# A change to a kernel

A Trainium2 kernel in raw Bass. Each change is traced through the code before it is run; then its result is given, and at the end why.

## The inputs

From the reference program:

~~~python
kernel_name = 'mk_audio_tower_d1_tok_audfeat512_r4_48f5ca'
~~~

The reference program's inputs, by name, type and shape:

~~~text
x: float32 [4, 32, 750]
L0_tok_W_ve: float32 [128, 32]
L0_tok_b_ve: float32 [128]
L0_tok_W_lin: float32 [128, 128]
L0_tok_b_lin: float32 [128]
L0_attn_basis: float32 [128, 128]
L0_attn_shared_q_w: float32 [128, 128]
L0_attn_shared_k_w: float32 [128, 128]
L0_attn_v_coeffs: float32 [128, 128]
L0_attn_o_coeffs: float32 [128, 128]
L0_attn_decay_logits: float32 [4]
L0_attn_out_scale: float32 []
L0_ffn_W1: float32 [128, 128]
L0_ffn_b1: float32 [128]
L0_ffn_W2: float32 [128, 128]
L0_ffn_b2: float32 [128]
~~~

## The kernel

This version passes the check below. Parts that the changes do not touch are left out, as marked.

~~~python
from contextlib import ExitStack
import concourse.bass as bass
from concourse import mybir
F32 = mybir.dt.float32
F32R = mybir.dt.float32r
ALU = mybir.AluOpType
ACT = mybir.ActivationFunctionType
B, CH, T = 4, 32, 750
D = 128
H, HD = 4, 32
C = 125
NC = T // C
W4 = B * C
STK = 3 * CH + 2
LATE = (NC - 2) * C
MID, TAIL = T // 2 + 1, T - C
ALPHA = 0.1
EPS_LN = 1e-5
EPS_L2 = 1e-12
ONE = 180.0
NBUF = 3
ROWS = ((0, 112), (112, C))
WARM = 8
GR = 96
assert NC * C == T and B * CH == 128 and H * HD == D
def build(nc, x, w_tok, w_att, w_base, w_ffn, out):
    with ExitStack() as ctx:
        def sb(name, shape, dt=F32):
            return ctx.enter_context(nc.sbuf_tensor(name, shape, dt))
        def sem(name):
            return ctx.enter_context(nc.semaphore(name))
        IC = sb("ident_and_centring", [D, 2, D])
# ... lines 33 to 35 left out
        WT = sb("w_tok", [D, D + CH + 3])
        lin_T, VE = WT[:, 0:D], WT[:, D:D + CH + 2]
        BL = WT[:, D + CH + 2:D + CH + 3]
        WA = sb("w_att", [D, 2 * D + H + 3])
        wqk, lg_col, lg_row = WA[:, 0:2 * D], WA[:, 2 * D:2 * D + 1], WA[0:C, 2 * D + 1:2 * D + 1 + H]
        b1_col, osc = WA[:, 2 * D + 1 + H:2 * D + 2 + H], WA[:, 2 * D + 2 + H:2 * D + 3 + H]
        WB = sb("w_base", [D, 3 * D])
        vc_T, oc_T, basis_T = WB[:, 0:D], WB[:, D:2 * D], WB[:, 2 * D:3 * D]
        WF = sb("w_ffn", [D, 3 * D])
# ... lines 45 to 47 left out
        wqk_c = sb("wqk_c", [D, 2 * D])
        proj_T = sb("proj_T", [D, 3, STK])
        v_w = sb("v_w", [D, D])
        w1_T = sb("w1_T", [D, D])
        o_T = sb("o_T", [D, D])
        w_stk = sb("w_stk", [STK, 4 * D], F32R)
        LOW = slice(2 * CH, 3 * CH + 1)
        Q0, K0, V0, H0 = 0, D, 2 * D, 3 * D
# ... lines 56 to 65 left out
        before = sb("before", [C, C])
# ... lines 67 to 80 left out
        z = sb("z", [D, T])
        z_hi = sb("z_hi", [D, T + 2], F32R)
        z_lo = sb("z_lo", [D, T + 2], F32R)
        z_stk = sb("z_stk", [STK, NC, B, C], F32R)
        quad = sb("quad", [D, 3, T])
        ss_row = sb("ss_row", [GR, T])
        squares = sb("squares", [C, 3, NC * B])
        nrm = sb("nrm", [C, 3, NC * B])
        rec = sb("rec", [C, 3, NC * B])
        sc_v = sb("sc_v", [C, NC * B])
        minus_half = sb("minus_half", [C, B])
        def bufs(name, shape):
            return [sb(f"{name}{n}", shape) for n in range(NBUF)]
# ... lines 94 to 112 left out
        s_ps, kra_ps = (ctx.enter_context(nc.psum_tensor(n, [128, 2048], F32)) for n in ("s_ps", "kra_ps"))
        s0_ps, s1_ps, s2_ps, s3_ps = (s_ps[:, n * 512:(n + 1) * 512] for n in range(4))
        k0_ps, k1_ps, r_ps, a_ps = (kra_ps[:, n * 512:(n + 1) * 512] for n in range(4))
        k_ps = kra_ps[:, 0:1024]
        sc_ps = [s0_ps, s1_ps, s2_ps, s3_ps]
        st_ps = k0_ps[:, 0:B * HD]
        gram3 = a_ps[:, 0:3 * (CH + 1)].rearrange("p (a b) -> p a b", a=3)
        x_tail, x_head, x_mid, tok_in, att_in, base_in, ffn_in_d = (
            sem(n) for n in ("x_tail", "x_head", "x_mid", "tok_in", "att_in", "base_in", "ffn_in_d"))
        pool_c, ident_ok, centre_ok, tril_ok, ones_ok, half_ok, before_ok, zone_ok, one_ok, zero_ok, floor_ok = (
            sem(n) for n in ("pool_c", "ident_ok", "centre_ok", "tril_ok", "ones_ok",
                             "half_ok", "before_ok", "zone_ok", "one_ok", "zero_ok", "floor_ok"))
        warm_ok = sem("warm_ok")
        table_ok, exp_ok, dec_u, dec_ok, pow_ok, dmask_ok, keypow_ps, keypow_ok = (
            sem(n) for n in ("table_ok", "exp_ok", "dec_u", "dec_ok", "pow_ok", "dmask_ok", "keypow_ps",
                             "keypow_ok"))
        proj_ps, proj_ok, wqkc_ps, wqkc_ok, projc_ps, projc_ok, qkrep_ps, qkbias_ps, qkbias_ok, qkT_ps, qkT_ok = (
            sem(n) for n in ("proj_ps", "proj_ok", "wqkc_ps", "wqkc_ok", "projc_ps", "projc_ok", "qkrep_ps",
                             "qkbias_ps", "qkbias_ok", "qkT_ps", "qkT_ok"))
        mix_ps, vw_ok, oT_ok, w1_ps, w1_ok, whi_ok, wlo_ok, stack_ps, stkhi_ok, wstk_ok, gram_ps, gramc_ok = (
            sem(n) for n in ("mix_ps", "vw_ok", "oT_ok", "w1_ps", "w1_ok", "whi_ok", "wlo_ok", "stack_ps", "stkhi_ok",
                             "wstk_ok", "gram_ps", "gramc_ok"))
        keep_ok, x10_ok, diff_ok, fwd_ok, bwd_ok, part_ok, rest_ok, z0_ok, z1_ok, z_rest = (
            sem(n) for n in ("keep_ok", "x10_ok", "diff_ok", "fwd_ok", "bwd_ok", "part_ok", "rest_ok", "z0_ok",
                             "z1_ok", "z_rest"))
        pad_ok, hi0_ok, hi1_ok, lo0_ok, lo1_ok, zhi_ok, zlo_ok, zstk0_d, zstk_d = (
            sem(n) for n in ("pad_ok", "hi0_ok", "hi1_ok", "lo0_ok", "lo1_ok", "zhi_ok", "zlo_ok", "zstk0_d", "zstk_d"))
        quad_ps, gz_ok, late_ok, ss_ps, ss_ok, sst_ps, norm_ok, root_ok, scale_ok, stat_v = (
            sem(n) for n in ("quad_ps", "gz_ok", "late_ok", "ss_ps", "ss_ok", "sst_ps", "norm_ok", "root_ok", "scale_ok",
                             "stat_v"))
        (q_s, k_s, qT_ok, kT_ok, kv_s, kd_ok, vs_ok, h_s, h_ok, score_s, prob_ok, qd_ok, rT_s, rT_ok, st_s, st_ok,
         at_s, h2_ok, bn_ok, mv_ok, ve2_ok, rstd2_ok, xn_ok, xn5_ok, xT_s, xT_ok, f1_s, gT_ok, h2b_ok, f2_s, y_ok) = (
            sem(n) for n in ("q_s", "k_s", "qT_ok", "kT_ok", "kv_s", "kd_ok", "vs_ok", "h_s", "h_ok", "score_s",
                             "prob_ok", "qd_ok", "rT_s", "rT_ok", "st_s", "st_ok", "at_s", "h2_ok", "bn_ok",
                             "mv_ok", "ve2_ok", "rstd2_ok", "xn_ok", "xn5_ok", "xT_s", "xT_ok", "f1_s", "gT_ok",
                             "h2b_ok", "f2_s", "y_ok"))
        out_ok = [sem(f"out_ok{n}") for n in range(NBUF)]
        LAST = NC - 1
        GROUPS = [(NC - 2, NC), (0, NC - 2)]
        SLOT = [2, 0, 1]
        def flat(tile):
            return tile.rearrange("p b f -> p (b f)")
        def by_bank(banks, n):
            return banks[:, :].rearrange("p (b w) -> p b w", b=B)[:, :, n * (C + 1):n * (C + 1) + C]
        def batches(part):
            return (0, B) if part is None else (part * B // 2, (part + 1) * B // 2)
        def done(i, part=None):
            return i + 1 + (part or 0)
        def turned_sums(group):
            return r_ps[0:C, 0:2 * GR] if group == 0 else k1_ps[0:C, 0:4 * GR]
        def sum_bank(group):
            return (r_ps, s1_ps)[group]
        def h_bank(i):
            return k1_ps if i == LAST else a_ps
        def form_bank(piece):
            return (k0_ps[:, 0:2 * C], k0_ps[:, 2 * C:4 * C], k1_ps[:, 0:2 * C],
                    s0_ps[:, 0:LATE], s1_ps[:, 0:LATE], s0_ps[:, 0:LATE])[piece]
        def att_bank(part):
            return k0_ps if part == 1 else a_ps
        def turn_bank(i, part):
            if part is not None:
                return (s0_ps, k1_ps)[part]
            return {LAST - 2: s0_ps, LAST - 1: s3_ps}.get(i, r_ps)
        def f1_bank(i, part):
            if part is not None:
                return (r_ps, s0_ps)[part]
            return s1_ps if i >= LAST - 2 else s0_ps
        def f2_bank(i, part):
            if part is not None:
                return (s3_ps, k0_ps)[part]
            return s2_ps if i >= LAST - 2 else s1_ps
        block = ctx.enter_context(nc.Block())
        @block.sync
        def _(sp):
            sp.dma_start(xt[:, TAIL:T + 1], x[:, TAIL:T + 1]).then_inc(x_tail, 16)
            sp.dma_start(xt[:, 0:MID], x[:, 0:MID]).then_inc(x_head, 16)
            sp.dma_start(xt[:, MID:TAIL], x[:, MID:TAIL]).then_inc(x_mid, 16)
            sp.dma_start(WB[:, :], w_base).then_inc(base_in, 16)
            sp.dma_start(WF[:, :], w_ffn).then_inc(ffn_in_d, 16)
            def stack(part, src, c0, c1, landed):
                for b in range(B):
                    sp.dma_start(z_stk[part * CH:(part + 1) * CH, c0:c1, b, :].bitcast(F32),
                                 src[b * CH:(b + 1) * CH, c0 * C:c1 * C].bitcast(F32)
                                 .rearrange("p (c t) -> p c t", t=C)).then_inc(landed, 16)
            sp.wait_ge(hi0_ok, 1)
            sp.wait_ge(hi1_ok, 1)
            stack(0, z_hi, NC - 2, NC, zstk0_d)
            stack(2, z_hi, NC - 2, NC, zstk0_d)
            sp.wait_ge(lo0_ok, 1)
            sp.wait_ge(lo1_ok, 1)
            stack(1, z_lo, NC - 2, NC, zstk0_d)
            sp.wait_ge(zhi_ok, 1)
            stack(0, z_hi, 0, NC - 2, zstk_d)
            stack(2, z_hi, 0, NC - 2, zstk_d)
            sp.wait_ge(zlo_ok, 1)
            stack(1, z_lo, 0, NC - 2, zstk_d)
            for i in range(LAST):
                c = LAST - i
                sp.wait_ge(y_ok, i + 1)
                for r0, r1 in ROWS:
                    sp.dma_start(out[r0:r1, c, :, :],
                                 y[i % NBUF][r0:r1, :, :]).then_inc(out_ok[i % NBUF], 16)
            for part, b0 in enumerate((0, B // 2)):
                sp.wait_ge(y_ok, NC + part)
                r0, r1 = ROWS[0]
                sp.dma_start(out[r0:r1, 0, b0:b0 + B // 2, :],
                             y[LAST % NBUF][r0:r1, b0:b0 + B // 2, :]).then_inc(out_ok[LAST % NBUF], 16)
            for n in range(NBUF):
                sp.wait_ge(out_ok[n], 32 * (NC // NBUF + (n == LAST % NBUF)))
        @block.gpsimd
        def _(pool):
            pool.memset(ident, 0.0).then_inc(pool_c, 1)
            pool.wait_ge(pool_c, 1)
            pool.affine_select(out=ident, in_=ident, compare_op=ALU.not_equal, fill=1.0, base=0,
# ... lines 227 to 233 left out
            pool.wait_ge(half_ok, 1)
            for words in (z_hi, z_lo):
                pool.memset(words[:, T:T + 2].bitcast(F32), 0.0).then_inc(pad_ok, 1)
            pool.wait_ge(pad_ok, 2)
            rest = slice(0, LATE)
            pool.wait_ge(x10_ok, 1)
# ... lines 240 to 245 left out
            pool.wait_ge(tril_ok, 2)
            pool.memset(z_stk[3 * CH:STK, :, :, :].bitcast(F32), ONE).then_inc(zone_ok, 1)
            pool.wait_ge(zone_ok, 1)
            pool.wait_ge(fwd_ok, 2)
# ... lines 250 to 254 left out
            def quads(piece):
                group, a = divmod(piece, 3)
                t0, t1 = GROUPS[group][0] * C, GROUPS[group][1] * C
                pool.wait_ge(gz_ok, piece + 1)
                if group == 0:
                    pool.wait_ge(z0_ok, 1)
                    pool.wait_ge(z1_ok, 1)
                pool.tensor_tensor(quad[:, a, t0:t1], gram_z[piece % 3][:, 0:t1 - t0], z[:, t0:t1], ALU.mult)\
                    .then_inc(late_ok, 1)
            for piece in range(3):
                quads(piece)
            pool.wait_ge(zhi_ok, 1)
            pool.tensor_tensor(z_lo[:, rest], z[:, rest], z_hi[:, rest].bitcast(F32), ALU.subtract).then_inc(zlo_ok, 1)
            def distance(i):
                n = i % NBUF
                pool.wait_ge(qT_ok, i + 1)
                pool.wait_ge(pow_ok, 1)
                if i > NBUF:
                    pool.wait_ge(rT_s, i - NBUF + 1)
                pool.tensor_tensor(q_dec[n][:, :, :], qT[n][:, :, :],
                                   qry_pow.unsqueeze(1).broadcast_to([D, B, C]), ALU.mult).then_inc(qd_ok, 1)
            def rsqrt(i, part=None):
                n, (b0, b1) = i % NBUF, batches(part)
                pool.wait_ge(half_ok, 1)
                pool.wait_ge(mv_ok, B * i + b1)
                pool.tensor_scalar(ve2[n][:, b0:b1], mv[n][:, b0:b1, 1], EPS_LN, None, ALU.add).then_inc(ve2_ok, 1)
                pool.wait_ge(ve2_ok, done(i, part))
                if i >= NBUF:
                    pool.wait_ge(xn_ok, B * (i - NBUF + 1))
                pool.tensor_tensor(rstd2[n][:, b0:b1], ve2[n][:, b0:b1], minus_half[:, b0:b1], ALU.pow)\
                    .then_inc(rstd2_ok, 1)
            def add_b2(i, part=None):
                n, (b0, b1) = i % NBUF, batches(part)
                pool.wait_ge(ffn_in_d, 16)
                pool.wait_ge(h2_ok, B * i + b1)
                if i >= NBUF:
                    pool.wait_ge(y_ok, i - NBUF + 1)
                pool.tensor_tensor(h2_b[n][:, b0:b1, :], h2[n][:, b0:b1, :],
                                   b2_row.unsqueeze(1).broadcast_to([C, b1 - b0, D]), ALU.add)\
                    .then_inc(h2b_ok, 1)
# ... lines 295 to 311 left out
        def _(act):
# ... lines 313 to 321 left out
            act.activation(proj[:, 0:B * CH].rearrange("p (n c) -> p n c", n=B),
                           a_ps[:, 0:CH].unsqueeze(1).broadcast_to([D, B, CH]), ACT.Copy).then_inc(proj_ok, 1)
            act.wait_ge(wqkc_ps, 1)
            act.activation(wqk_c[:, :], r_ps[:, 0:2 * D], ACT.Copy).then_inc(wqkc_ok, 1)
            act.wait_ge(x_head, 16)
            act.wait_ge(x_mid, 16)
            act.activation(x10[:, :], xt[:, 0:LATE + 1], ACT.Copy, scale=10.0).then_inc(x10_ok, 1)
            def high_words(j):
                span = slice((LAST - j) * C, (NC - j) * C)
                act.wait_ge((z0_ok, z1_ok)[j], 1)
                act.activation(z_hi[:, span], z[:, span], ACT.Copy).then_inc((hi0_ok, hi1_ok)[j], 1)
            act.wait_ge(qkrep_ps, 1)
            act.activation(w_hi[:, :], k0_ps[:, 0:2 * D], ACT.Copy).then_inc(whi_ok, 1)
            high_words(0)
            act.wait_ge(projc_ps, 1)
            act.activation(proj_T[:, 0, :], k1_ps[:, 0:STK], ACT.Copy).then_inc(projc_ok, 1)
            act.wait_ge(qkbias_ps, 1)
            act.activation(qk_bias[:, :], r_ps[:, 2 * D:2 * D + 2], ACT.Copy, scale=ONE).then_inc(qkbias_ok, 1)
            high_words(1)
            act.wait_ge(mix_ps, 1)
            act.activation(v_w[:, :], a_ps[:, 0:D], ACT.Copy).then_inc(vw_ok, 1)
            act.activation(o_T[:, :], a_ps[:, D:2 * D], ACT.Copy, scale=osc).then_inc(oT_ok, 1)
            act.wait_ge(qkT_ps, 1)
            act.activation(proj_T[:, 1:3, :].rearrange("p a b -> p (a b)"), r_ps[:, 0:2 * STK], ACT.Copy)\
                .then_inc(qkT_ok, 1)
            def early_queries(j):
                act.wait_ge(q_s, j + 1)
                act.wait_ge(k_s, j + 1)
                act.wait_ge(qkbias_ok, 1)
                act.activation(qT[j][:, :, :], by_bank((s_ps, kra_ps)[j], 0), ACT.Identity, bias=qk_bias[:, 0:1])\
                    .then_inc(qT_ok, 1)
            def early_keys(j):
                act.wait_ge(k_s, j + 1)
                act.wait_ge(qkbias_ok, 1)
                act.activation(kT[j][:, :, :], by_bank((s_ps, kra_ps)[j], 1), ACT.Identity, bias=qk_bias[:, 1:2])\
                    .then_inc(kT_ok, 1)
            def q_out(i):
                act.wait_ge(q_s, i + 1)
                if i >= NBUF:
                    act.wait_ge(qd_ok, i - NBUF)
                    act.wait_ge(score_s, H * (i - NBUF + 1))
                act.activation(flat(qT[i % NBUF][:, :, :]), s2_ps[:, 0:W4], ACT.Copy).then_inc(qT_ok, 1)
            def k_out(i):
                act.wait_ge(k_s, i + 1)
                if i >= NBUF:
                    act.wait_ge(score_s, H * (i - NBUF + 1))
                act.activation(flat(kT[i % NBUF][:, :, :]), s3_ps[:, 0:W4], ACT.Copy).then_inc(kT_ok, 1)
            def h_out(i):
                act.wait_ge(h_s, i + 1)
                if i >= NBUF:
                    act.wait_ge(h2_ok, B * (i - NBUF + 1))
                act.activation(flat(h_tok[i % NBUF][:, :, :]), h_bank(i)[0:C, :], ACT.Copy, scale=1.0 / ONE).then_inc(h_ok, 1)
            def r_out(i, part=None):
                b0, b1 = batches(part)
                act.wait_ge(rT_s, i + 1)
                if i >= NBUF:
                    act.wait_ge(at_s, i - NBUF + 1)
                act.activation(flat(rT[i % NBUF][:, b0:b1, :]), r_ps[:, b0 * C:b1 * C], ACT.Copy).then_inc(rT_ok, 1)
            def normed(i):
                n = i % NBUF
                act.wait_ge(rstd2_ok, i + 1)
                act.wait_ge(h2_ok, B * (i + 1))
                if i >= NBUF:
                    act.wait_ge(xT_s, i - NBUF + 1)
                for b in range(B):
                    act.activation(xn[n][:, b, :], h2[n][:, b, :], ACT.Copy, scale=rstd2[n][:, b:b + 1])\
                        .then_inc(xn_ok, 1)
            def ffn_in(i, part=None):
                n, (b0, b1) = i % NBUF, batches(part)
                act.wait_ge(xT_s, done(i, part))
                if i >= NBUF:
                    act.wait_ge(f1_s, i - NBUF + 1)
                act.activation(flat(xT[n][:, b0:b1, :]), turn_bank(i, part)[:, b0 * C:b1 * C], ACT.Copy)\
                    .then_inc(xT_ok, 1)
            def ffn_gelu(i, part=None):
                n, (b0, b1) = i % NBUF, batches(part)
                act.wait_ge(f1_s, done(i, part))
                if i >= NBUF:
                    act.wait_ge(f2_s, i - NBUF + 1)
                act.activation(flat(gT[n][:, b0:b1, :]), f1_bank(i, part)[:, b0 * C:b1 * C], ACT.Gelu,
                               bias=b1_col).then_inc(gT_ok, 1)
            def sums_out(group):
                t0, t1 = GROUPS[group][0] * C, GROUPS[group][1] * C
                act.wait_ge(ss_ps, group + 1)
                act.activation(ss_row[:, t0:t1], sum_bank(group)[0:GR, 0:t1 - t0], ACT.Identity, bias=gram_c[:, 0:1])\
                    .then_inc(ss_ok, 1)
            def roots(group):
                cols = slice(GROUPS[group][0] * B, GROUPS[group][1] * B)
                act.wait_ge(norm_ok, group + 1)
                act.activation(nrm[:, :, cols], squares[:, :, cols], ACT.Sqrt).then_inc(root_ok, 1)
            def gram_out(piece):
                group, a = divmod(piece, 3)
                n = (GROUPS[group][1] - GROUPS[group][0]) * C
                act.wait_ge(quad_ps, max(piece + 1, 2))
                if piece >= 3:
                    act.wait_ge(late_ok, piece - 2)
                act.activation(gram_z[piece % 3][:, 0:n], form_bank(piece), ACT.Identity,
                               bias=gram_lin[:, a:a + 1]).then_inc(gz_ok, 1)
            for j in range(2):
                early_queries(j)
                early_keys(j)
            act.wait_ge(gram_ps, 1)
            act.activation(gram[:, :, :], gram3[:, :, 0:CH], ACT.Copy).then_inc(gramc_ok, 1)
            act.activation(gram_lin[:, :], gram3[:, :, CH], ACT.Copy, scale=2.0 * ONE).then_inc(gramc_ok, 1)
            act.activation(gram_c[2 * CH:GR, :], a_ps[2 * CH:GR, D:D + 1], ACT.Copy,
                           bias=EPS_LN * ONE * ONE, scale=ONE * ONE / D).then_inc(gramc_ok, 1)
            act.activation(gram_c[0:2 * CH, :], a_ps[0:2 * CH, D:D + 1], ACT.Copy, scale=ONE * ONE)\
                .then_inc(gramc_ok, 1)
            act.wait_ge(stack_ps, 1)
            act.activation(w_stk[:, :], r_ps[0:STK, :], ACT.Copy).then_inc(stkhi_ok, 1)
            for piece in range(3):
                gram_out(piece)
            act.wait_ge(z_rest, 1)
            act.activation(z_hi[:, 0:LATE], z[:, 0:LATE], ACT.Copy).then_inc(zhi_ok, 1)
            act.activation(table_in[:, :], keep[:, 0:1], ACT.Sqrt).then_inc(table_ok, 1)
            sums_out(0)
            act.wait_ge(keypow_ps, 1)
            act.wait_ge(w1_ps, 1)
            act.activation(key_pow[:, :], a_ps[0:C, 0:D], ACT.Copy).then_inc(keypow_ok, 1)
            act.activation(w1_T[:, :], a_ps[:, D:2 * D], ACT.Copy).then_inc(w1_ok, 1)
            gram_out(3)
            roots(0)
            gram_out(4)
            h_out(0)
            r_out(0)
            gram_out(5)
            sums_out(1)
            r_out(1)
            h_out(1)
            q_out(2)
            k_out(2)
            roots(1)
            act.activation(table_in[:, :], keep[:, 0:1], ACT.Gelu).then_inc(table_ok, 1)
            for i in range(2, LAST):
                normed(i - 2)
                ffn_in(i - 2)
                h_out(i)
                ffn_gelu(i - 2)
                q_out(i + 1)
# ... lines 461 to 475 left out
            for part, b0 in enumerate((0, B // 2)):
                act.wait_ge(y_ok, NC + part)
                r0, r1 = ROWS[1]
                act.dma_start(out[r0:r1, 0, b0:b0 + B // 2, :],
                              y[LAST % NBUF][r0:r1, b0:b0 + B // 2, :]).then_inc(out_ok[LAST % NBUF], 16)
        @block.vector
        def _(dve):
# ... lines 483 to 499 left out
            def backward(t0, t1, keeps, init):
                span = slice(t1 - 1, t0 - 1 if t0 else None, -1)
                dve.tensor_tensor_scan(bwd[:, span], keeps, xt[:, span], init, ALU.mult, ALU.add).then_inc(bwd_ok, 1)
            def differences(t0, t1):
                dve.tensor_tensor(xd[:, t0:t1], xt[:, t0 + 1:t1 + 1], xt[:, t0:t1], ALU.subtract).then_inc(diff_ok, 1)
            def parts(t0, t1, count):
                dve.wait_ge(diff_ok, count)
                dve.wait_ge(bwd_ok, count)
                dve.scalar_tensor_tensor(out=part_z[:, t0:t1], in0=xd[:, t0:t1], scalar=10.0, in1=bwd[:, t0:t1],
                                         op0=ALU.mult, op1=ALU.add).then_inc(part_ok, 1)
            def channels(t0, t1, count, landed):
                dve.wait_ge(part_ok, count)
                dve.wait_ge(fwd_ok, 2)
                dve.tensor_tensor(z[:, t0:t1], part_z[:, t0:t1], fwd[:, t0:t1], ALU.subtract).then_inc(landed, 1)
            dve.wait_ge(x_tail, 16)
            dve.wait_ge(keep_ok, 5)
# ... lines 516 to 529 left out
            def low_words(j):
                span = slice((LAST - j) * C, (NC - j) * C)
                dve.wait_ge((hi0_ok, hi1_ok)[j], 1)
                dve.tensor_tensor(z_lo[:, span], z[:, span], z_hi[:, span].bitcast(F32), ALU.subtract)\
                    .then_inc((lo0_ok, lo1_ok)[j], 1)
            dve.wait_ge(whi_ok, 1)
            dve.tensor_tensor(w_lo[:, :], k0_ps[:, 0:2 * D], w_hi[:, :].bitcast(F32), ALU.subtract).then_inc(wlo_ok, 1)
# ... lines 537 to 549 left out
            def decay(h):
                dve.tensor_tensor_scan(dmask[:, h, ::-1], dec_row[:, 2, h:h + 1].broadcast_to([C, C]),
                                       before[:, ::-1], 0.0, ALU.mult, ALU.add).then_inc(dmask_ok, 1)
            def squared(group):
                c0, c1 = GROUPS[group]
                dve.wait_ge(sst_ps, group + 1)
                dve.wait_ge(floor_ok, 2)
                dve.tensor_tensor(squares[:, :, c0 * B:c1 * B].rearrange("p a (c b) -> p a c b", b=B),
                                  turned_sums(group).rearrange("p (c a x) -> p a c x", a=3, x=CH)[:, :, :, 0:B],
                                  floor_c[:, :].unsqueeze(2).unsqueeze(3).broadcast_to([C, 3, c1 - c0, B]), ALU.max)\
                    .then_inc(norm_ok, 1)
            def scales(group):
                k, cols = 2 * group, slice(GROUPS[group][0] * B, GROUPS[group][1] * B)
                n = cols.stop - cols.start
                dve.wait_ge(root_ok, group + 1)
                dve.scalar_tensor_tensor(out=nrm[:, 0:2, cols], in0=nrm[:, 2:3, cols].broadcast_to([C, 2, n]),
                                         scalar=EPS_L2, in1=nrm[:, 0:2, cols], op0=ALU.mult, op1=ALU.max)\
                    .then_inc(stat_v, 1)
                dve.wait_ge(stat_v, k + 1)
                dve.reciprocal(rec[:, :, cols], nrm[:, :, cols]).then_inc(stat_v, 1)
                dve.wait_ge(stat_v, k + 2)
                dve.tensor_tensor(sc_v[:, cols], rec[:, 1, cols], rec[:, 2, cols], ALU.mult).then_inc(scale_ok, 1)
            kv = k_ps[0:C, :].rearrange("p (b f) -> p b f", b=B)
            def probs(i, h):
                if i == 0:
                    dve.wait_ge(dmask_ok, h + 1)
                if h == 0 and i >= 2:
                    dve.wait_ge(rT_s, i - 1)
                dve.wait_ge(score_s, H * i + h + 1)
                dve.tensor_tensor(prob[i % 2][:, h, :, :],
                                  sc_ps[h][0:C, 0:W4].rearrange("p (b t) -> p b t", b=B),
                                  dmask[:, h, :].unsqueeze(1).broadcast_to([C, B, C]), ALU.mult)\
                    .then_inc(prob_ok, 1)
            def keys(i):
                n = i % NBUF
                dve.wait_ge(kv_s, i + 1)
                if i == 0:
                    dve.wait_ge(keypow_ok, 1)
                if i >= NBUF:
                    dve.wait_ge(st_s, i - NBUF + 1)
                dve.tensor_tensor(k_dec[n][:, :, :], kv[:, :, 0:D],
                                  key_pow[:, :].unsqueeze(1).broadcast_to([C, B, D]), ALU.mult).then_inc(kd_ok, 1)
            def values(i):
                n, c = i % NBUF, LAST - i
                dve.wait_ge(kv_s, i + 1)
                dve.wait_ge(scale_ok, 1 if i < 2 else 2)
                if i >= NBUF:
                    dve.wait_ge(rT_s, i - NBUF + 1)
                    dve.wait_ge(st_s, i - NBUF + 1)
                v = kv[:, :, D:2 * D] if i < LAST else k0_ps[0:C, :].rearrange("p (b f) -> p b f", b=B)
                dve.tensor_tensor(v_sc[n][:, :, :], v,
                                  sc_v[:, c * B:c * B + B].unsqueeze(2)
                                  .broadcast_to([C, B, D]), ALU.mult).then_inc(vs_ok, 1)
            def carry_on(i):
                dve.wait_ge(st_s, i + 1)
                new = flat(state[i % NBUF][:, :, :])
                if i == 0:
                    dve.tensor_copy(new, st_ps).then_inc(st_ok, 1)
                else:
                    if i >= NBUF:
                        dve.wait_ge(rT_s, i - NBUF + 2)
                    dve.wait_ge(st_ok, i)
                    dve.wait_ge(pow_ok, 1)
                    dve.scalar_tensor_tensor(out=new, in0=flat(state[(i - 1) % NBUF][:, :, :]), scalar=chunk_pow,
                                             in1=st_ps, op0=ALU.mult, op1=ALU.add).then_inc(st_ok, 1)
            def last_sum(i, part=None):
                n, (b0, b1) = i % NBUF, batches(part)
                dve.wait_ge(f2_s, done(i, part))
                dve.wait_ge(h2b_ok, done(i, part))
                if i >= NBUF:
                    dve.wait_ge(out_ok[n], 32 * (i // NBUF))
                dve.tensor_tensor(y[n][:, b0:b1, :],
                                  f2_bank(i, part)[0:C, b0 * D:b1 * D].rearrange("p (b f) -> p b f", f=D),
                                  h2_b[n][:, b0:b1, :], ALU.add).then_inc(y_ok, 1)
# ... lines 624 to 636 left out
            def statistics(i, part=None):
                n, (b0, b1) = i % NBUF, batches(part)
                for b in range(b0, b1):
                    dve.wait_ge(h2_ok, B * i + b + 1)
                    dve.bn_stats(bn6[n][:, b, :], h2[n][:, b, :]).then_inc(bn_ok, 1)
                if i >= NBUF:
                    dve.wait_ge(ve2_ok, i - NBUF + 1)
                for b in range(b0, b1):
                    dve.wait_ge(bn_ok, B * i + b + 1)
                    dve.bn_aggr(mv[n][:, b, :], bn6[n][:, b, :]).then_inc(mv_ok, 1)
            def last_normed(part):
                n, (b0, b1) = LAST % NBUF, batches(part)
                dve.wait_ge(rstd2_ok, NC + part)
                if LAST >= NBUF and part == 0:
                    dve.wait_ge(xT_s, LAST - NBUF + 1)
                for b in range(b0, b1):
                    dve.wait_ge(h2_ok, B * LAST + b + 1)
                    dve.tensor_scalar(xn[n][:, b, :], h2[n][:, b, :], rstd2[n][:, b:b + 1], None, ALU.mult)\
                        .then_inc(xn5_ok, 1)
# ... lines 656 to 661 left out
            dve.wait_ge(stkhi_ok, 1)
            dve.tensor_tensor(w_stk[LOW, :], r_ps[LOW, :], w_stk[LOW, :].bitcast(F32), ALU.subtract)\
                .then_inc(wstk_ok, 1)
            dve.tensor_tensor_scan(powers[:, :], dec_col[:, 2:3].broadcast_to([D, C + 1]), first_one[:, :],
# ... lines 666 to 706 left out
        def _(pe):
            pe.wait_ge(warm_ok, 1)
            def unread(n):
                for _ in range(n):
                    pe.matmul(s3_ps[:, 0:D], warm[:, :], warm[:, :], start=True, stop=True)
            unread(WARM)
            pe.wait_ge(tok_in, 16)
            pe.matmul(a_ps[:, 0:CH + 2], lin_T, VE, start=True, stop=True).then_inc(proj_ps, 1)
            pe.wait_ge(att_in, 16)
            pe.wait_ge(centre_ok, 1)
            pe.matmul(r_ps[:, 0:2 * D], centre, wqk, start=True, stop=True).then_inc(wqkc_ps, 1)
            unread(1)
            pe.wait_ge(proj_ok, 2)
            pe.matmul(k1_ps[:, 0:STK], centre, stk_proj, start=True, stop=True).then_inc(projc_ps, 1)
            pe.wait_ge(wqkc_ok, 1)
            pe.matmul(k0_ps[:, 0:2 * D], proj[:, 0:B * CH], wqk_c[:, :], start=True, stop=True).then_inc(qkrep_ps, 1)
            pe.wait_ge(base_in, 16)
            pe.matmul(a_ps[:, 0:D], basis_T, vc_T, start=True, stop=True)
            pe.matmul(a_ps[:, D:2 * D], oc_T, basis_T, start=True, stop=True).then_inc(mix_ps, 1)
            for n in range(2):
                ins = pe.matmul(r_ps[:, 2 * D + n:2 * D + n + 1], wqk_c[:, n * D:(n + 1) * D],
                                proj[:, B * CH:B * CH + 1], start=True, stop=True)
            ins.then_inc(qkbias_ps, 1)
            unread(1)
            TERMS = ((w_hi, z_hi), (w_hi, z_lo), (w_lo, z_hi))
            def early_qk(j, banks):
                pe.wait_ge(wlo_ok, 1)
                pe.wait_ge(pad_ok, 2)
                pe.wait_ge((lo0_ok, lo1_ok)[j], 1)
                if j == 1:
                    pe.wait_ge(qkT_ok, 1)
                    pe.wait_ge(oT_ok, 1)
                for n, (col, landed) in enumerate(((Q0, q_s), (K0, k_s))):
                    for term, (weights, words) in enumerate(TERMS):
                        for b in range(B):
                            rows, at = slice(b * CH, (b + 1) * CH), b * 512 + n * (C + 1)
                            ins = pe.matmul(banks[:, at:at + C + 1], weights[rows, col:col + D],
                                            words[rows, (LAST - j) * C:(NC - j) * C + 1],
                                            start=(term == 0), stop=(term == len(TERMS) - 1))
                    ins.then_inc(landed, 1)
            def stacks():
                pe.wait_ge(qkT_ok, 1)
                pe.wait_ge(vw_ok, 1)
                pe.wait_ge(qT_ok, 2)
                pe.wait_ge(kT_ok, 2)
                pe.matmul(r_ps[0:STK, Q0:V0], proj_T[:, 0, :], wqk, start=True, stop=True)
                pe.matmul(r_ps[0:STK, V0:H0], proj_T[:, 0, :], v_w[:, :], start=True, stop=True)
                pe.matmul(r_ps[0:STK, H0:H0 + D], stk_proj, ident, start=True, stop=True).then_inc(stack_ps, 1)
            def forms():
                pe.wait_ge(qT_ok, 2)
                pe.wait_ge(kT_ok, 2)
                for a in range(3):
                    for b in range(B):
                        pe.matmul(a_ps[b * CH:(b + 1) * CH, a * (CH + 1):(a + 1) * (CH + 1)], proj_T[:, a, 0:CH],
                                  proj_T[:, a, 2 * CH:3 * CH + 1], start=True, stop=True)
                for a in range(3):
                    rows = slice(SLOT[a] * CH, (SLOT[a] + 1) * CH)
                    ins = pe.matmul(a_ps[rows, D:D + 1], proj_T[:, a, 3 * CH:3 * CH + 1].broadcast_to([D, CH]),
                                    proj_T[:, a, 3 * CH:3 * CH + 1], start=True, stop=True)
                ins.then_inc(gram_ps, 1)
            def quads(piece):
                group, a = divmod(piece, 3)
                t0, t1 = GROUPS[group][0] * C, GROUPS[group][1] * C
                if piece == 0:
                    pe.wait_ge(gramc_ok, 4)
                    pe.wait_ge(z0_ok, 1)
                    pe.wait_ge(z1_ok, 1)
                if piece == 3:
                    pe.wait_ge(z_rest, 1)
                    pe.wait_ge(prob_ok, H + 1)
                if piece == 4:
                    pe.wait_ge(prob_ok, H + 2)
                if piece == 5:
                    pe.wait_ge(gz_ok, 4)
                for b in range(B):
                    rows = slice(b * CH, (b + 1) * CH)
                    ins = pe.matmul(form_bank(piece)[rows, :], gram[rows, a, :], z[rows, t0:t1], start=True, stop=True)
                ins.then_inc(quad_ps, 1)
            def sums(group):
                t0, t1 = GROUPS[group][0] * C, GROUPS[group][1] * C
                if group == 0:
                    pe.wait_ge(ones_ok, 2 * B)
                    pe.wait_ge(wstk_ok, 1)
                    pe.wait_ge(late_ok, 3)
                else:
                    pe.wait_ge(gz_ok, 5)
                    pe.wait_ge(late_ok, 6)
                for a in range(3):
                    ins = pe.matmul(sum_bank(group)[SLOT[a] * CH:(SLOT[a] + 1) * CH, 0:t1 - t0],
                                    ones_blk[:, min(a, 1), :], quad[:, a, t0:t1], start=True, stop=True)
                ins.then_inc(ss_ps, 1)
            def turn_sums(group):
                c0, c1 = GROUPS[group]
                pe.wait_ge(ss_ok, group + 1)
                if group == 1:
                    pe.wait_ge(vs_ok, 2)
                    pe.wait_ge(kd_ok, 2)
                for c in range(c0, c1):
                    ins = pe.transpose(turned_sums(group)[:, (c - c0) * GR:(c - c0 + 1) * GR],
                                       ss_row[:, c * C:(c + 1) * C], ident[0:GR, 0:GR])
                ins.then_inc(sst_ps, 1)
            def stacked(i):
                pe.wait_ge(zone_ok, 1)
                pe.wait_ge(wstk_ok, 1)
                if i < 2:
                    pe.wait_ge(zstk0_d, 16 * 3 * B)
                else:
                    pe.wait_ge(zstk_d, 16 * 3 * B)
            def project_qk(i):
                stacked(i)
                pe.wait_ge(prob_ok, H * i - 1)
                moving = z_stk[:, LAST - i, :, :].rearrange("p b t -> p (b t)")
                pe.matmul(s2_ps[:, 0:W4], w_stk[:, Q0:Q0 + D], moving, start=True, stop=True).then_inc(q_s, 1)
                pe.wait_ge(prob_ok, H * i)
                pe.matmul(s3_ps[:, 0:W4], w_stk[:, K0:K0 + D], moving, start=True, stop=True).then_inc(k_s, 1)
            def project_kv(i):
                if i == 0:
                    stacked(i)
                    pe.wait_ge(gz_ok, 3)
                else:
                    pe.wait_ge(st_ok, i)
                if i == 2:
                    pe.wait_ge(norm_ok, 2)
                for b in range(B):
                    ins = pe.matmul(k_ps[0:C, b * 2 * D:(b + 1) * 2 * D], z_stk[:, LAST - i, b, :],
                                    w_stk[:, K0:K0 + 2 * D], start=True, stop=True)
                ins.then_inc(kv_s, 1)
            def project_v():
                pe.wait_ge(st_ok, LAST)
                for b in range(B):
                    ins = pe.matmul(k0_ps[0:C, b * D:(b + 1) * D], z_stk[:, 0, b, :], w_stk[:, V0:V0 + D],
                                    start=True, stop=True)
                ins.then_inc(kv_s, 1)
            def project_h(i):
                if i == 0:
                    stacked(i)
                    pe.wait_ge(keypow_ok, 1)
                    pe.wait_ge(w1_ok, 1)
                elif i < LAST:
                    pe.wait_ge(h2_ok, B * i)
                else:
                    pe.wait_ge(vs_ok, i)
                    pe.wait_ge(kd_ok, i)
                for b in range(B):
                    ins = pe.matmul(h_bank(i)[0:C, b * D:(b + 1) * D], z_stk[:, LAST - i, b, :],
                                    w_stk[:, H0:H0 + D], start=True, stop=True)
                ins.then_inc(h_s, 1)
            def scores(i):
                pe.wait_ge(qT_ok, i + 1)
                pe.wait_ge(kT_ok, i + 1)
                if i > 0:
                    pe.wait_ge(prob_ok, H * i)
                if i == 2:
                    pe.wait_ge(gz_ok, 6)
                    pe.wait_ge(ss_ok, 2)
                if i >= 3:
                    pe.wait_ge(gT_ok, i - 2)
                    pe.wait_ge(y_ok, i - 2)
                for b in range(B):
                    for h in range(H):
                        rows = slice(h * HD, (h + 1) * HD)
                        ins = pe.matmul(sc_ps[h][0:C, b * C:(b + 1) * C], kT[i % NBUF][rows, b, :],
                                        qT[i % NBUF][rows, b, :], start=True, stop=True)
                        if b == B - 1:
                            ins.then_inc(score_s, 1)
            def recall(i):
                pe.wait_ge(qd_ok, i)
                pe.wait_ge(st_ok, i)
                pe.wait_ge(rT_ok, i)
                if i >= 2:
                    pe.wait_ge(xT_ok, i - 1 if i < LAST else LAST - 2)
                for b in range(B):
                    for h in range(H):
                        rows = slice(h * HD, (h + 1) * HD)
                        pe.matmul(r_ps[rows, b * C:(b + 1) * C], state[(i - 1) % NBUF][rows, b, :],
                                  q_dec[i % NBUF][rows, b, :], start=(b == 0), stop=False, skip_group_check=True)
            def retrieve(i):
                n = i % NBUF
                pe.wait_ge(vs_ok, i + 1)
                pe.wait_ge(prob_ok, H * (i + 1))
                if i == 0:
                    pe.wait_ge(norm_ok, 1)
                for b in range(B):
                    for h in range(H):
                        cols = slice(h * HD, (h + 1) * HD)
                        ins = pe.matmul(r_ps[cols, b * C:(b + 1) * C], v_sc[n][:, b, cols],
                                        prob[i % 2][:, h, b, :], start=(i == 0 and b == 0),
                                        stop=(b == B - 1), skip_group_check=True)
                ins.then_inc(rT_s, 1)
            def carry(i):
                n = i % NBUF
                pe.wait_ge(kd_ok, i + 1)
                pe.wait_ge(vs_ok, i + 1)
                for b in range(B):
                    for h in range(H):
                        cols = slice(h * HD, (h + 1) * HD)
                        ins = pe.matmul(st_ps[cols, b * HD:(b + 1) * HD], k_dec[n][:, b, cols], v_sc[n][:, b, cols],
                                        start=True, stop=True)
                ins.then_inc(st_s, 1)
            def attention_out(i, part=None):
# ... lines 907 to 910 left out
                elif part == 0:
                    pe.wait_ge(h2_ok, B * i)
                else:
                    pe.wait_ge(vs_ok, i + 1)
                for b in range(b0, b1):
                    ins = pe.matmul(att_bank(part)[0:C, b * D:(b + 1) * D], rT[n][:, b, :], o_T[:, :],
                                    start=True, stop=True)
                ins.then_inc(at_s, 1)
            def ffn_turn(i, part=None):
# ... lines 920 to 924 left out
                elif i == LAST - 1:
                    pe.wait_ge(prob_ok, H * NC)
                elif part == 0:
                    pe.wait_ge(xT_ok, LAST - 1)
                else:
                    pe.wait_ge(h_ok, NC)
                for b in range(b0, b1):
                    if i < LAST:
                        pe.wait_ge(xn_ok, B * i + b + 1)
                    else:
                        pe.wait_ge(xn5_ok, b + 1)
                    ins = pe.transpose(turn_bank(i, part)[:, b * C:(b + 1) * C], xn[n][:, b, :], ident[0:C, 0:C])
                ins.then_inc(xT_s, 1)
            def ffn_1(i, part=None):
                n, (b0, b1) = i % NBUF, batches(part)
                if i < LAST - 2:
                    pe.wait_ge(prob_ok, H * (i + 2) + 1)
                elif i == LAST - 2:
                    pe.wait_ge(prob_ok, H * LAST + 2)
                elif i == LAST - 1:
                    pe.wait_ge(gT_ok, LAST - 1)
                pe.wait_ge(xT_ok, done(i, part))
                pe.matmul(f1_bank(i, part)[:, b0 * C:b1 * C], w1_T[:, :], flat(xT[n][:, b0:b1, :]),
                          start=True, stop=True).then_inc(f1_s, 1)
            def ffn_2(i, part=None):
                n, (b0, b1) = i % NBUF, batches(part)
                if i < LAST - 2:
                    pe.wait_ge(prob_ok, H * (i + 2) + 2)
                elif i == LAST - 2:
                    pe.wait_ge(prob_ok, H * LAST + 3)
                elif i == LAST - 1:
                    pe.wait_ge(y_ok, i)
                elif part == 0:
                    pe.wait_ge(xT_ok, LAST)
                else:
                    pe.wait_ge(h2_ok, B * NC)
                pe.wait_ge(gT_ok, done(i, part))
                for b in range(b0, b1):
                    ins = pe.matmul(f2_bank(i, part)[0:C, b * D:(b + 1) * D], gT[n][:, b, :], w2_T,
                                    start=True, stop=True)
                ins.then_inc(f2_s, 1)
            early_qk(0, s_ps)
            pe.wait_ge(projc_ok, 1)
            pe.wait_ge(qkbias_ok, 1)
            pe.matmul(r_ps[:, 0:STK], wqk[:, 0:D], proj_T[:, 0, :], start=True, stop=True)
            pe.matmul(r_ps[:, STK:2 * STK], wqk[:, D:2 * D], proj_T[:, 0, :], start=True, stop=True).then_inc(qkT_ps, 1)
            early_qk(1, kra_ps)
            scores(0)
            forms()
            stacks()
            for piece in range(3):
                quads(piece)
            scores(1)
            pe.wait_ge(pow_ok, 1)
            pe.wait_ge(tril_ok, 2)
            pe.transpose(a_ps[0:C, 0:D], powers[:, 0:C], ident).then_inc(keypow_ps, 1)
            pe.matmul(a_ps[:, D:2 * D], centre, w1_raw, start=True, stop=True).then_inc(w1_ps, 1)
            sums(0)
            quads(3)
            turn_sums(0)
            quads(4)
            project_kv(0)
            project_h(0)
            retrieve(0)
            carry(0)
            quads(5)
            project_kv(1)
            attention_out(0)
            recall(1)
            sums(1)
            retrieve(1)
            project_h(1)
            project_qk(2)
            carry(1)
            turn_sums(1)
            attention_out(1)
            for i in range(2, LAST):
                scores(i)
                ffn_turn(i - 2)
                project_kv(i)
                project_h(i)
                ffn_1(i - 2)
                recall(i)
# ... lines 1008 to 1013 left out
            scores(LAST)
            project_h(LAST)
            recall(LAST)
            ffn_turn(LAST - 2)
# ... lines 1018 to 1031 left out
def kernel(**inputs):
# ... lines 1033 to 1038 left out
    def col(v, n=1):
        return _np.repeat(v.reshape(-1, 1), n, axis=1)
    def every(v):
        return _np.broadcast_to(v.reshape(1, -1), (D, v.size))
# ... lines 1043 to 1052 left out
    for name, pieces in laid.items():
        v = _np.ascontiguousarray(_np.concatenate(pieces, axis=1))
        arrays[f"in_{name}_dram"] = v
        args.append(nc.dram_tensor(f"in_{name}_dram", v.shape, _mybir.dt.from_np(v.dtype), kind="ExternalInput").ap())
    args.append(nc.dram_tensor("out_dram", (C, NC, B, D), _mybir.dt.from_np(_np.dtype("float32")),
                               kind="ExternalOutput").ap())
    build(nc, *args)
    r = _run(nc, [arrays], core_ids=[0])
    return _np.ascontiguousarray(r.results[0]["out_dram"].transpose(2, 1, 0, 3).reshape(B, T, D))
~~~

## The check

Each version is built for the chip and then run in the instruction-level simulator with its race detector on. The run must end, and the outputs must be finite and agree with the reference within bounds. A version can fail by a data race, a semaphore race, a deadlock, NaN or inf, wrong values, a read of memory that it has not written, or a refusal by the build. The simulator fills memory that was never written with NaN and refuses most reads of bytes that still belong to an earlier tile. The race detector takes semaphore waits and drains, with what follows from them, as order. Queue order serves between TensorE's matmuls and transposes, except in the row-tile case below; on another engine it does not order a compute instruction's write after an earlier compute instruction's read, whatever the distance. It also counts as data races, when nothing orders them, two engines on one PSUM bank and 32-partition quadrant, reads included; two matmuls from different row tiles of one tiling mode into one bank and quadrant; and two Pool instructions in which different Q7 cores both read or both write the same 16 partitions, the cores being counted from each operand's start partition. A wait on an engine's compute instruction covers its earlier compute instructions. Most reads of SBUF or PSUM bytes last written under another tensor's name are refused, padding included.

## Change 1, to the kernel above

~~~diff
--- before.py
+++ after.py
@@ -135,8 +135,10 @@
         keep_ok, x10_ok, diff_ok, fwd_ok, bwd_ok, part_ok, rest_ok, z0_ok, z1_ok, z_rest = (
             sem(n) for n in ("keep_ok", "x10_ok", "diff_ok", "fwd_ok", "bwd_ok", "part_ok", "rest_ok", "z0_ok",
                              "z1_ok", "z_rest"))
-        pad_ok, hi0_ok, hi1_ok, lo0_ok, lo1_ok, zhi_ok, zlo_ok, zstk0_d, zstk_d = (
-            sem(n) for n in ("pad_ok", "hi0_ok", "hi1_ok", "lo0_ok", "lo1_ok", "zhi_ok", "zlo_ok", "zstk0_d", "zstk_d"))
+        pad_ok, hi0_ok, hi1_ok, lo0_ok, lo1_ok, zhi_ok, zlo_ok, hi0_d, lo0_d, hi_d, lo_d = (
+            sem(n) for n in ("pad_ok", "hi0_ok", "hi1_ok", "lo0_ok", "lo1_ok", "zhi_ok", "zlo_ok",
+                             "hi0_d", "lo0_d", "hi_d", "lo_d"))
+        zstk_d = [sem(f"zstk_d{i}") for i in range(NC)]
         quad_ps, gz_ok, late_ok, ss_ps, ss_ok, sst_ps, norm_ok, root_ok, scale_ok, stat_v = (
             sem(n) for n in ("quad_ps", "gz_ok", "late_ok", "ss_ps", "ss_ok", "sst_ps", "norm_ok", "root_ok", "scale_ok",
                              "stat_v"))
@@ -181,6 +183,7 @@
             if part is not None:
                 return (s3_ps, k0_ps)[part]
             return s2_ps if i >= LAST - 2 else s1_ps
+        words_d = [nc.dram_tensor(f"{n}_words", (B * CH, T), F32).ap() for n in ("high", "low")]
         block = ctx.enter_context(nc.Block())
         @block.sync
         def _(sp):
@@ -189,23 +192,37 @@
             sp.dma_start(xt[:, MID:TAIL], x[:, MID:TAIL]).then_inc(x_mid, 16)
             sp.dma_start(WB[:, :], w_base).then_inc(base_in, 16)
             sp.dma_start(WF[:, :], w_ffn).then_inc(ffn_in_d, 16)
-            def stack(part, src, c0, c1, landed):
-                for b in range(B):
-                    sp.dma_start(z_stk[part * CH:(part + 1) * CH, c0:c1, b, :].bitcast(F32),
-                                 src[b * CH:(b + 1) * CH, c0 * C:c1 * C].bitcast(F32)
-                                 .rearrange("p (c t) -> p c t", t=C)).then_inc(landed, 16)
+            def park(word, src, c0, c1, landed):
+                sp.dma_start(words_d[word][:, c0 * C:c1 * C], src[:, c0 * C:c1 * C].bitcast(F32)).then_inc(landed, 16)
+            def stack(part, word, i):
+                c = LAST - i
+                sp.dma_start(z_stk[part * CH:(part + 1) * CH, c, :, :].bitcast(F32),
+                             words_d[word][:, c * C:(c + 1) * C].rearrange("(b p) t -> p b t", p=CH))\
+                    .then_inc(zstk_d[i], 16)
             sp.wait_ge(hi0_ok, 1)
             sp.wait_ge(hi1_ok, 1)
-            stack(0, z_hi, NC - 2, NC, zstk0_d)
-            stack(2, z_hi, NC - 2, NC, zstk0_d)
+            park(0, z_hi, NC - 2, NC, hi0_d)
             sp.wait_ge(lo0_ok, 1)
             sp.wait_ge(lo1_ok, 1)
-            stack(1, z_lo, NC - 2, NC, zstk0_d)
+            park(1, z_lo, NC - 2, NC, lo0_d)
+            sp.wait_ge(hi0_d, 16)
+            for i in range(2):
+                stack(0, 0, i)
+                stack(2, 0, i)
+                if i == 0:
+                    sp.wait_ge(lo0_d, 16)
+                stack(1, 1, i)
             sp.wait_ge(zhi_ok, 1)
-            stack(0, z_hi, 0, NC - 2, zstk_d)
-            stack(2, z_hi, 0, NC - 2, zstk_d)
+            park(0, z_hi, 0, NC - 2, hi_d)
             sp.wait_ge(zlo_ok, 1)
-            stack(1, z_lo, 0, NC - 2, zstk_d)
+            park(1, z_lo, 0, NC - 2, lo_d)
+            sp.wait_ge(hi_d, 16)
+            for i in range(2, NC):
+                stack(0, 0, i)
+                stack(2, 0, i)
+                if i == 2:
+                    sp.wait_ge(lo_d, 16)
+                stack(1, 1, i)
             for i in range(LAST):
                 c = LAST - i
                 sp.wait_ge(y_ok, i + 1)
@@ -337,12 +354,12 @@
             act.activation(proj_T[:, 0, :], k1_ps[:, 0:STK], ACT.Copy).then_inc(projc_ok, 1)
             act.wait_ge(qkbias_ps, 1)
             act.activation(qk_bias[:, :], r_ps[:, 2 * D:2 * D + 2], ACT.Copy, scale=ONE).then_inc(qkbias_ok, 1)
-            high_words(1)
             act.wait_ge(mix_ps, 1)
             act.activation(v_w[:, :], a_ps[:, 0:D], ACT.Copy).then_inc(vw_ok, 1)
             act.activation(o_T[:, :], a_ps[:, D:2 * D], ACT.Copy, scale=osc).then_inc(oT_ok, 1)
+            high_words(1)
             act.wait_ge(qkT_ps, 1)
-            act.activation(proj_T[:, 1:3, :].rearrange("p a b -> p (a b)"), r_ps[:, 0:2 * STK], ACT.Copy)\
+            act.activation(proj_T[:, 1:3, :].rearrange("p a b -> p (a b)"), k1_ps[:, 0:2 * STK], ACT.Copy)\
                 .then_inc(qkT_ok, 1)
             def early_queries(j):
                 act.wait_ge(q_s, j + 1)
@@ -727,7 +744,9 @@
                 ins = pe.matmul(r_ps[:, 2 * D + n:2 * D + n + 1], wqk_c[:, n * D:(n + 1) * D],
                                 proj[:, B * CH:B * CH + 1], start=True, stop=True)
             ins.then_inc(qkbias_ps, 1)
-            unread(1)
+            pe.wait_ge(projc_ok, 1)
+            pe.matmul(k1_ps[:, 0:STK], wqk[:, 0:D], proj_T[:, 0, :], start=True, stop=True)
+            pe.matmul(k1_ps[:, STK:2 * STK], wqk[:, D:2 * D], proj_T[:, 0, :], start=True, stop=True).then_inc(qkT_ps, 1)
             TERMS = ((w_hi, z_hi), (w_hi, z_lo), (w_lo, z_hi))
             def early_qk(j, banks):
                 pe.wait_ge(wlo_ok, 1)
@@ -736,6 +755,7 @@
                 if j == 1:
                     pe.wait_ge(qkT_ok, 1)
                     pe.wait_ge(oT_ok, 1)
+                    pe.wait_ge(qkbias_ok, 1)
                 for n, (col, landed) in enumerate(((Q0, q_s), (K0, k_s))):
                     for term, (weights, words) in enumerate(TERMS):
                         for b in range(B):
@@ -808,10 +828,7 @@
             def stacked(i):
                 pe.wait_ge(zone_ok, 1)
                 pe.wait_ge(wstk_ok, 1)
-                if i < 2:
-                    pe.wait_ge(zstk0_d, 16 * 3 * B)
-                else:
-                    pe.wait_ge(zstk_d, 16 * 3 * B)
+                pe.wait_ge(zstk_d[i], 16 * 3)
             def project_qk(i):
                 stacked(i)
                 pe.wait_ge(prob_ok, H * i - 1)
@@ -820,8 +837,9 @@
                 pe.wait_ge(prob_ok, H * i)
                 pe.matmul(s3_ps[:, 0:W4], w_stk[:, K0:K0 + D], moving, start=True, stop=True).then_inc(k_s, 1)
             def project_kv(i):
+                if i < 2:
+                    stacked(i)
                 if i == 0:
-                    stacked(i)
                     pe.wait_ge(gz_ok, 3)
                 else:
                     pe.wait_ge(st_ok, i)
@@ -964,10 +982,6 @@
                                     start=True, stop=True)
                 ins.then_inc(f2_s, 1)
             early_qk(0, s_ps)
-            pe.wait_ge(projc_ok, 1)
-            pe.wait_ge(qkbias_ok, 1)
-            pe.matmul(r_ps[:, 0:STK], wqk[:, 0:D], proj_T[:, 0, :], start=True, stop=True)
-            pe.matmul(r_ps[:, STK:2 * STK], wqk[:, D:2 * D], proj_T[:, 0, :], start=True, stop=True).then_inc(qkT_ps, 1)
             early_qk(1, kra_ps)
             scores(0)
             forms()
@@ -979,12 +993,12 @@
             pe.wait_ge(tril_ok, 2)
             pe.transpose(a_ps[0:C, 0:D], powers[:, 0:C], ident).then_inc(keypow_ps, 1)
             pe.matmul(a_ps[:, D:2 * D], centre, w1_raw, start=True, stop=True).then_inc(w1_ps, 1)
+            project_kv(0)
+            project_h(0)
             sums(0)
             quads(3)
             turn_sums(0)
             quads(4)
-            project_kv(0)
-            project_h(0)
             retrieve(0)
             carry(0)
             quads(5)
~~~

### Trace

1. Hunks in order.
 - Semaphores: `zstk0_d, zstk_d` become `hi0_d, lo0_d, hi_d, lo_d` and a list `zstk_d[0..5]`.
 - `words_d`: two new DRAM tensors (128, 750) F32.
 - SP: `park` writes z_hi/z_lo to DRAM; `stack` reads DRAM into `z_stk` per chunk.
 - ACT: `high_words(1)` moves behind the `v_w` and `o_T` copies; the qkT copy reads k1_ps instead of r_ps.
 - PE: one `unread(1)` goes; the two qkT matmuls go to k1_ps, ahead of `early_qk(0)`; `early_qk(1)` also waits `qkbias_ok`.
 - `stacked(i)` waits `zstk_d[i]` at 48; `project_kv` calls it for i < 2.
 - PE: `project_kv(0)` and `project_h(0)` move ahead of `sums(0)`.

2. DRAM bounce: is each read after its write? `park(0, z_hi, 4, 6, hi0_d)` writes columns 500:750 of `words_d[0]` and adds 16. `sp.wait_ge(hi0_d, 16)` precedes `stack(0, 0, 0)`, which reads columns 625:750, and `stack(2, 0, 0)`. For low words, `if i == 0: sp.wait_ge(lo0_d, 16)` precedes `stack(1, 1, 0)`. For i = 1, columns 500:625 rest on the same waits. Middle trip i = 2: c = 3, columns 375:500, after `hi_d` and `lo_d`. Last i = 5: c = 0, columns 0:125. The Trainium skill (DMA: Bandwidth & Descriptors) says the full increment means the data has landed; each park semaphore has one DMA, so 16 is its full count. Ordered throughout.

3. Shapes and partitions. The destination `z_stk[part*32:(part+1)*32, c, :, :]` is [32, 4, 125]. The source `(b p) t -> p b t` with p=32 is [32, 4, 125] on the DRAM side, where moving rows in a later dim is an ordinary DRAM step. The SBUF side steps partitions in dim 0 only. Last dims are contiguous runs of 125. Both sides are F32. Legal on the printed lines.

4. Can `zstk_d[i]` be met by the wrong increments? Three DMAs of 16 give 48, and the wait is `16 * 3`: the total. For LOW rows, `stack(2, ...)` fills partitions 64:96 and Pool fills 96:98 under `zone_ok`, which `stacked` waits for. What of i = 3, 4, 5? `project_qk(i)` for i ≥ 2 calls `stacked(i)`; the loop calls for later i are partly left out. For i = 2 the call `project_qk(2)` is printed ahead of the loop's `project_kv(2)`.

5. qkT in k1_ps: is the old content finished with? `pe.matmul(k1_ps[:, 0:STK], centre, stk_proj ...)` is read by ACT into `proj_T[:, 0, :]`, which adds `projc_ok`; the new `pe.wait_ge(projc_ok, 1)` stands before the rewrite. That covers both the bank and the operand `proj_T[:, 0, :]`. The output is 196 columns, within 512. ACT waits `qkT_ps` and reads `k1_ps[:, 0:2 * STK]`, exactly what was written. The next k1 writer is `early_qk(1, kra_ps)`, after `qkT_ok`. Both sides hold.

6. Other banks under `early_qk(1)`: k0 was read by w_hi and w_lo, covered by `wlo_ok`; r_ps holds the bias columns, covered by the new `qkbias_ok` wait; a_ps was read by v_w and o_T, covered by `oT_ok`. The removed `unread(1)` wrote s3_ps only, carried no increment and had no reader.

7. Does the early `projc_ok` wait on PE form a cycle? ACT reaches that copy after `whi_ok` (needs `qkrep_ps`, issued earlier) and `high_words(0)` (needs `z0_ok`). `early_qk(0)` already needed `lo0_ok`, hence `hi0_ok`, hence `z0_ok`, before any of its matmuls, so DVE reaches z0 without `q_s`. `qkbias_ps` and `mix_ps` are issued before the PE wait. ACT then does `high_words(1)` on `z1_ok` and waits `qkT_ps`, which needs only `projc_ok`. No cycle here; the left-out DVE lines are not guessed at.

8. The moved `project_kv(0)`. It waits zone, wstk, `zstk_d[0]` ≥ 48 and `gz_ok` ≥ 3. Banks k0 and k1 held form pieces 0, 1 and 2, read by the three `gram_out` calls that raise `gz_ok` to 3. ACT reaches these after `stack_ps`, which PE has already issued. `wstk_ok` comes from DVE after `stkhi_ok`, and no printed wait there needs `ss_ps`. It can issue.

9. The moved `project_h(0)`. It writes `h_bank(0)` = a_ps and first runs, for i == 0, `pe.wait_ge(keypow_ok, 1)` and `pe.wait_ge(w1_ok, 1)`. Who raises them? Only ACT: `act.activation(key_pow...)` adds `keypow_ok` and `act.activation(w1_T...)` adds `w1_ok`. Where do they stand in the ACT stream? The order printed is: gram_out 0, 1, 2; wait `z_rest`; z_hi rest; table load; `sums_out(0)`; then `act.wait_ge(keypow_ps, 1)`, `act.wait_ge(w1_ps, 1)` and the two copies. No ACT hunk of the diff touches this part.

10. `sums_out(0)` begins with `act.wait_ge(ss_ps, group + 1)`, i.e. `ss_ps` ≥ 1. The only increment of `ss_ps` is in PE's `sums(group)`. After the change PE runs the powers transpose, the w1 matmul, `project_kv(0)`, `project_h(0)` and then `sums(0)`. So PE stands at `keypow_ok` ≥ 1 with value 0, before `sums(0)`; ACT stands at `ss_ps` ≥ 1 with value 0, before the key_pow copy. In the old order `sums(0)` came first and opened ACT's wait.

11. Could anything slip past? The Trainium skill (PSUM) states that ScalarE's queue is strict FIFO and that matmuls start and complete in program order; reordering on PE is only the LDWEIGHTS pull-ahead. This is raw code, with no scheduler to move instructions. Neither semaphore has another printed producer. The cycle closes on every schedule.

12. Remaining places: `quads(3)`, `turn_sums(0)`, `quads(4)` and everything after lie behind the cycle. Before it, no printed pair of accesses was left unordered: a_ps is not rewritten until after the blocked waits, and k0/k1 are guarded by `gz_ok`. The one unknown before execution is whether `nc.dram_tensor` without a kind builds; no printed line speaks against it.

13. Weighing: steps 9 to 11 give a two-engine cycle, PE on `keypow_ok` against ACT on `ss_ps`, certain and met before any output after the early stage. The bounce and the bank move look ordered. The forecast is a deadlock.

Verdict before the run: it deadlocks (chance of passing: 3 in 100).

### Result

The version deadlocked.

~~~text
DeadlockException: Deadlock detected!
simulate(): machine quiescent with 6 timeline(s) still parked — deadlock:
  Core 0: ACT waits for PE, PE waits for ACT.
  Core 0: ACT is stuck at I-310 (Activation, kernel.py:423): ss_ps (Sem180) is 0 and must be >= 1. PE I-1034 (Matmult, kernel.py:815) would add 1, but comes 8 instructions after I-1024, where PE is stuck; 1 more instruction would add to it.
  Core 0: PE is stuck at I-1024 (EventSemaphore, just before kernel.py:869): keypow_ok (Sem126) is 0 and must be >= 1. ACT I-313 (Activation, kernel.py:457) would add 1, but comes 2 instructions after I-310, where ACT is stuck.
  Core 0: DVE is stuck at I-550 (EventSemaphore, just before kernel.py:574): sst_ps (Sem182) is 0 and must be >= 1. PE I-1043 (Matmult, kernel.py:825) would add 1, but comes 15 instructions after I-1024, where PE is stuck; 1 more instruction would add to it.
  Core 0: SP is stuck at I-90 (DMACopy, kernel.py:230): y_ok (Sem217) is 0 and must be >= 1. DVE I-652 (TensorTensor, kernel.py:638) would add 1, but comes 59 instructions after I-550, where DVE is stuck; 6 more instructions would add to it.
  Core 0: PL is stuck at I-159 (EventSemaphore, just before kernel.py:279): scale_ok (Sem185) is 0 and must be >= 1. DVE I-557 (TensorTensor, kernel.py:588) would add 1, but comes 4 instructions after I-550, where DVE is stuck; 1 more instruction would add to it.
~~~

## Trying a fix

Steps 9 and 10 found it: PE I-1024 waits for `keypow_ok` 1 in the moved `project_h(0)`, while ACT I-310 waits for `ss_ps` 1 in `sums_out(0)`. Taking the two a_ps copies before `sums_out(0)` breaks the cycle and keeps PE's new order.

~~~diff
--- before.py
+++ after.py
@@ -452,9 +452,9 @@
             act.activation(z_hi[:, 0:LATE], z[:, 0:LATE], ACT.Copy).then_inc(zhi_ok, 1)
             act.activation(table_in[:, :], keep[:, 0:1], ACT.Sqrt).then_inc(table_ok, 1)
-            sums_out(0)
             act.wait_ge(keypow_ps, 1)
             act.wait_ge(w1_ps, 1)
             act.activation(key_pow[:, :], a_ps[0:C, 0:D], ACT.Copy).then_inc(keypow_ok, 1)
             act.activation(w1_T[:, :], a_ps[:, D:2 * D], ACT.Copy).then_inc(w1_ok, 1)
+            sums_out(0)
             gram_out(3)
             roots(0)
~~~

PE issues `keypow_ps` and `w1_ps` before `project_kv(0)`, so ACT can make both copies and release `project_h(0)`; `sums(0)` then opens `sums_out(0)`, and `ss_ok` still guards `turn_sums(0)`. No semaphore count or space changes. The risk lies in the code behind the old deadlock: the left-out DVE order, the earlier bank writes and the per-chunk waits for later chunks. The printed guards cover these, so a pass is likely. Chance of passing: 85 in 100.

The patched version passed the check.

The pass confirms that the cycle is gone and that the change's other hunks hold together in this check; no hunk was tested alone, and the patched version was not run on a chip. The patch cures the fault and adds no wait. It gives up `sums_out(0)` running ahead of the two copies on ACT; PE keeps its new order. No other printed place needs mending. The forecast's trust in printed guards leaves the left-out DVE order to the run.

## Why change 1 failed

The deciding rule comes from the code: each engine meets its waits in program order, and `keypow_ok` and `ss_ps` each have one producing engine, so two waits that stand ahead of each other's producers never end. Before the change `sums(0)` stood ahead of `project_h(0)` on PE and opened ACT's wait. A chip would hang too, since nothing else raises either semaphore (not run).

The trace in hindsight. The trace's forecast was right, and by the reported cause; steps 9 and 10 decided it. One reason in step 12 is false: it says that a_ps is not rewritten until after the blocked waits, but `early_qk(1)`, `forms`, the powers transpose and the w1 matmul all rewrite it earlier. Those writes are ordered by `oT_ok`, by `qT_ok` and `kT_ok` at 2, and by `gramc_ok` at 4, so the step's conclusion stands. The counts hold: `16 * 3` is three stacks of 16 per chunk, and 196 columns is twice 98. The first run also bears out steps 7 and 8: PE got past `projc_ok`, `gz_ok` and `wstk_ok` and stopped only at `keypow_ok`. The build doubt of step 12 about `nc.dram_tensor` without a kind is settled, since the program was built and simulated. Steps 4 and 7 mark left-out lines and rest nothing on them; the patched version's pass answers step 4's question for the check.

To carry over. When a block with waits is moved earlier on one engine, list each wait it carries, find the producer on the other engine, and check that no wait ahead of that producer is fed, directly or through further waits, only by an instruction that now stands behind the carried wait.
